# A change to a kernel

A Trainium2 kernel in Tile. Each change is traced through the code before it is run; then its result is given, and at the end why.

## The inputs

From the reference program:

~~~python
kernel_name = 'mk_decoder_postln_d1_seqx_r2_0d2d95'
~~~

The reference program's inputs, by name, type and shape:

~~~text
x: float32 [8, 512, 512]
ctx_1024: float32 [8, 512, 512]
mask_BxS2_bf1: bool [8, 512]
L0_attn_ln_w: float32 [512]
L0_attn_ln_b: float32 [512]
L0_attn_in_proj_w: float32 [512, 2048]
L0_attn_conv_w: float32 [1024, 4]
L0_attn_conv_b: float32 [1024]
L0_attn_x_proj_w: float32 [1024, 64]
L0_attn_dt_proj_w: float32 [32, 1024]
L0_attn_dt_proj_b: float32 [1024]
L0_attn_A_log: float32 [1024, 16]
L0_attn_D_param: float32 [1024]
L0_attn_out_proj_w: float32 [1024, 512]
L0_attn_res_scale: float32 [1]
L0_xattn_Wq: float32 [512, 512]
L0_xattn_bq: float32 [512]
L0_xattn_Wk: float32 [512, 512]
L0_xattn_bk: float32 [512]
L0_xattn_Wv: float32 [512, 512]
L0_xattn_bv: float32 [512]
L0_xattn_Wo: float32 [512, 512]
L0_xattn_bo: float32 [512]
L0_ffn_wg: float32 [32, 512]
L0_ffn_w1: float32 [32, 512, 512]
L0_ffn_w2: float32 [32, 512, 512]
L0_ffn_w3: float32 [32, 512, 512]
L0_ffn_sw1: float32 [512, 512]
L0_ffn_sw2: float32 [512, 512]
L0_ffn_sw3: float32 [512, 512]
~~~

## The kernel

This version passes the check below. Parts that the changes do not touch are left out, as marked.

~~~python
from contextlib import ExitStack
import concourse.bass as bass
import concourse.tile as tile
from concourse import mybir
from concourse.masks import make_identity
F32 = mybir.dt.float32
I32 = mybir.dt.int32
U8 = mybir.dt.uint8
AF = mybir.ActivationFunctionType
ALU = mybir.AluOpType
AX = mybir.AxisListType
PSUM = bass.MemoryType.PSUM
DRAM = bass.MemoryType.DRAM
P = 128
B, S, D = 8, 512, 512
DC = D // P
EPS = 1e-5
LN_EXP = "natural_log_exp_and_others"
DI = 1024
NST = 16
RANK = 32
CC = DI // P
T = 256
NT_ = T // P
NG = 4
HP = P // 2
NPB = 3
NH = 16
HD = 32
SC = S // P
E = 32
K = 4
G = 8
EG = E // G
LG = 4
N = B * S
CAP = int(1.25 * N * K / E)
SLOTS = E * CAP
CJ = CAP // P
HALF = CAP // 2
ROW = D + E + 1
def rsqrt(nc, pool, var, n, name):
    v = pool.tile([P, n], F32, tag=f"{name}v")
    nc.vector.tensor_scalar(v, var, EPS, None, ALU.add)
    r = pool.tile([P, n], F32, tag=f"{name}r")
    nc.scalar.activation(r, v, AF.Ln)
    nc.scalar.activation(r, r, AF.Exp, scale=-0.5)
    m = pool.tile([P, n], F32, tag=f"{name}m")
# ... lines 49 to 51 left out
    o = pool.tile([P, n], F32, tag=f"{name}o")
    nc.vector.tensor_tensor(o, r, m, ALU.mult)
    return o
def layernorm(nc, pool, tiles, outs, name):
    n = len(tiles)
    mv = pool.tile([P, n, 2], F32, tag=f"{name}mv")
    for j, t in enumerate(tiles):
        st = pool.tile([P, 6], F32, tag=f"{name}st")
        nc.vector.bn_stats(st, t)
        nc.vector.bn_aggr(mv[:, j, :], st)
    r = rsqrt(nc, pool, mv[:, :, 1], n, name)
    less = pool.tile([P, n], F32, tag=f"{name}less")
    nc.vector.scalar_tensor_tensor(less, mv[:, :, 0], -1.0, r, ALU.mult, ALU.mult)
    for j, (t, o) in enumerate(zip(tiles, outs)):
        nc.scalar.activation(o, t, AF.Identity, bias=less[:, j : j + 1], scale=r[:, j : j + 1])
def layers(ctx, tc, a, x1d, filld, based, xbuf):
    nc = tc.nc
    cp = ctx.enter_context(tc.tile_pool(name="l_const", bufs=1))
    sm = ctx.enter_context(tc.tile_pool(name="l_small", bufs=2))
    gm = ctx.enter_context(tc.tile_pool(name="l_gate", bufs=1))
    p1 = ctx.enter_context(tc.tile_pool(name="l_p1", bufs=1))
    p2 = ctx.enter_context(tc.tile_pool(name="l_p2", bufs=2))
    p3 = ctx.enter_context(tc.tile_pool(name="l_p3", bufs=2))
    bcp = ctx.enter_context(tc.tile_pool(name="l_bc", bufs=4))
    dp = ctx.enter_context(tc.tile_pool(name="l_dram", bufs=2, space=DRAM))
    psm = ctx.enter_context(tc.tile_pool(name="l_psm", bufs=2, space=PSUM))
    psy = ctx.enter_context(tc.tile_pool(name="l_psy", bufs=1, space=PSUM))
    pss = ctx.enter_context(tc.tile_pool(name="l_pss", bufs=2, space=PSUM))
    pso = ctx.enter_context(tc.tile_pool(name="l_pso", bufs=1, space=PSUM))
    ident = cp.tile([P, P], F32, name="l_ident")
    make_identity(nc, ident)
    twice = cp.tile([P, HP], F32, name="l_twice")
    nc.vector.tensor_tensor(twice, ident[:, 0:HP], ident[:, HP:P], ALU.add)
    def const(name, shape, src):
        t = cp.tile(shape, F32, name=f"l_{name}")
        nc.sync.dma_start(t, src)
        return t
    def rows(w):
        return w.rearrange("(c p) f -> p c f", p=P)
    lnw = const("lnw", [P, DC], a["ln_w"])
    lnb = const("lnb", [P, DC], a["ln_b"])
    cw = const("cw", [P, CC, 4], rows(a["conv_w"]))
# ... lines 94 to 97 left out
    dpar = const("dpar", [P, CC], a["D_param"])
    rs = const("rs", [P, 1], a["res_scale"].partition_broadcast(P))
    aneg = cp.tile([P, CC, 2, NST // NG, NG // 2], F32, name="l_aneg")
# ... lines 101 to 110 left out
    conv_tail = cp.tile([P, CC, 3], F32, name="l_conv_tail")
    state = cp.tile([P, CC, NST // NG, NG], F32, name="l_state")
    nothing = cp.tile([P, NG, 1], F32, name="l_nothing")
    nc.gpsimd.memset(nothing, 0.0)
    das = [cp.tile([P, NG, T + 1], F32, name=f"l_da{i}") for i in range(2)]
# ... lines 116 to 121 left out
    bo = const("bo", [P, D], a["bo"].partition_broadcast(P))
    wg = const("wg", [P, DC, E], rows(a["wg"]))
    ones = cp.tile([P, P], F32, name="l_ones")
    nc.gpsimd.memset(ones, 1.0)
    before = cp.tile([P, P], F32, name="l_before")
# ... lines 127 to 129 left out
    lower = cp.tile([P, G, G], F32, name="l_lower")
# ... lines 131 to 139 left out
    early = cp.tile([P, SC, E], F32, name="l_early")
# ... lines 141 to 143 left out
    first = cp.tile([P, SC, E], F32, name="l_first")
    nc.gpsimd.iota(
        first, pattern=[[0, SC], [CAP, E]], base=-SLOTS, channel_multiplier=0, allow_small_or_imprecise_dtypes=True
    )
    taken = cp.tile([P, SC + 1, E], F32, name="l_taken")
    nc.gpsimd.memset(taken, 0.0)
    qas, kas = [], []
    for i in range(NPB):
        qas.append(cp.tile([P, S], F32, name=f"l_qa{i}"))
        kas.append(cp.tile([P, S], F32, name=f"l_ka{i}"))
# ... lines 154 to 156 left out
    va = cp.tile([P, SC, NH // 2, 3 * HD], F32, name="l_va")
    nc.gpsimd.memset(va[:, :, :, HD : 2 * HD], 1.0)
    mu8 = p3.tile([P, D], F32, tag="row", name="mu8").bitcast(U8)[0:B, 0:S]
    nc.sync.dma_start(mu8, a["mask"])
    fl = p3.tile([P, D], F32, tag="row", name="fl")
    nc.vector.tensor_copy(fl[0:B, :], mu8)
    nc.vector.tensor_scalar(fl[0:B, :], fl[0:B, :], -1.0, 1e8, ALU.add, ALU.mult)
    nc.sync.dma_start(filld, fl[0:B, :])
    def big(tag, name):
        return p1.tile([P, SC * (ROW if tag == "s1" else D)], F32, tag=tag, name=name)
    def quad(tag, name):
        return big(tag, name)[:, 0 : DC * S].rearrange("p (c t) -> p c t", c=DC)
    zero = big("s3", "zero")[:, 0:ROW]
    nc.gpsimd.memset(zero, 0.0)
    nc.gpsimd.iota(zero.bitcast(I32)[:, D + E :], pattern=[[0, 1]], base=N, channel_multiplier=1)
    nc.sync.dma_start(based[N : N + P, :], zero[:, 0:D])
    def clear(e):
        nc.sync.dma_start(
            xbuf[e * CAP : (e + 1) * CAP, :].rearrange("(j p) d -> p j d", p=P),
            zero.unsqueeze(1).to_broadcast([P, CJ, ROW]),
        )
    def pieces():
        w_in, w_out = rows(a["in_proj_w"]), rows(a["out_proj_w"])
        xs = [w_in[:, :, 2 * q * P : 2 * (q + 1) * P] for q in range(CC // 2)]
        zs = [w_in[:, :, DI + 2 * q * P : DI + 2 * (q + 1) * P] for q in range(CC // 2)]
        outs = [w_out[:, 2 * q : 2 * q + 2, :] for q in range(CC // 2)]
        n = B * (S // T)
        order = list(xs)
        for i in range(n):
            order += (outs if i else []) + zs + (xs if i + 1 < n else [])
        order += outs
        got = None
        for src in order + [None]:
            nxt = None
            if src is not None:
                nxt = p2.tile([P, 4 * 2 * P], F32, tag="wm", name="wm").rearrange(
                    "p (c f) -> p c f", c=src.shape[1]
                )
                nc.sync.dma_start(nxt, src)
            if got is not None:
                yield got
            got = nxt
    piece = pieces()
    def load_x(b, t, f):
        f["xt"] = xt = p1.tile([P, NT_, D], F32, tag="xt", name="xt")
        nc.sync.dma_start(xt, a["x"][b, t * T : (t + 1) * T, :].rearrange("(j p) d -> p j d", p=P))
    def norm_x(f):
        xt = f["xt"]
        xs = [xt[:, j, :] for j in range(NT_)]
        layernorm(nc, sm, xs, xs, "ln1")
    def flip_x(q, f):
        if q == 0:
            f["xnT"], f["xs"] = p1.tile([P, DC, T], F32, tag="xnT", name="xnT"), {}
        xn, xnT = f["xt"], f["xnT"]
        ps = psm.tile([P, 2, T], F32, tag="mm", name="ps_t")
        for i in range(2):
            dc = 2 * q + i
            for j in range(NT_):
                nc.tensor.transpose(ps[:, i, j * P : (j + 1) * P], xn[:, j, dc * P : (dc + 1) * P], ident)
        def scaled():
            for i in range(2):
                dc = 2 * q + i
                nc.scalar.activation(
                    xnT[:, dc, :], ps[:, i, :], AF.Identity, bias=lnb[:, dc : dc + 1], scale=lnw[:, dc : dc + 1]
                )
        return scaled
    def project(f, name):
        w = next(piece)
        ps = psm.tile([P, 2, T], F32, tag="mm", name=name)
        for i in range(2):
            for dc in range(DC):
                nc.tensor.matmul(
                    ps[:, i, :],
                    w[:, dc, i * P : (i + 1) * P],
                    f["xnT"][:, dc, :],
                    start=(dc == 0),
                    stop=(dc == DC - 1),
                )
        return ps
    def convolve(t, q, f):
        c0 = 2 * q
        ps = project(f, "ps_x")
        def first_tap():
            xp = p1.tile([P, 2, T + 3], F32, tag="xp", name="xp")
            if t == 0:
                nc.gpsimd.memset(xp[:, :, 0:3], 0.0)
            else:
                nc.gpsimd.tensor_copy(xp[:, :, 0:3], conv_tail[:, c0 : c0 + 2, :])
            nc.scalar.copy(xp[:, :, 3:], ps)
            if t < S // T - 1:
                nc.gpsimd.tensor_copy(conv_tail[:, c0 : c0 + 2, :], xp[:, :, T : T + 3])
            f["xs"][q] = xs = p2.tile([P, 2, T], F32, tag="xs", name="xs", bufs=6)
            for i in range(2):
                c = c0 + i
                nc.scalar.activation(
                    xs[:, i, :], xp[:, i, 0:T], AF.Identity, bias=cb[:, c : c + 1], scale=cw[:, c, 0:1]
                )
            def other_taps():
                for i in range(2):
                    acc = xs[:, i, :]
                    for k in range(1, 4):
                        nc.vector.scalar_tensor_tensor(
                            acc, xp[:, i, k : k + T], cw[:, c0 + i, k : k + 1], acc, ALU.mult, ALU.add
                        )
            return other_taps
        return first_tap
    def gate_x(q, f):
        if q == 0:
            f["zs"] = p1.tile([P, CC, T], F32, tag="zs", name="zs")
        ps = project(f, "ps_z")
        return lambda: nc.scalar.copy(f["zs"][:, 2 * q : 2 * q + 2, :], ps) and None
    def silu(*tiles):
        for v in tiles:
            tc.keep_in_program_order(nc.scalar.activation(v, v, AF.Silu))
        tc.keep_in_program_order(nc.scalar.preload_act_table_set(LN_EXP))
    def x_proj(f):
        psd = psm.tile([P, 2, T], F32, tag="mm", name="ps_d")
        for c in range(CC):
            nc.tensor.matmul(
                psd[0:64, 0, :], w_x[:, c, :], f["xs"][c // 2][:, c % 2, :], start=(c == 0), stop=(c == CC - 1)
            )
        def spill():
            f["xd"] = xd = p1.tile([64, T], F32, tag="xd", name="xd")
            nc.scalar.copy(xd, psd[0:64, 0, :])
            f["scr"] = scr = dp.tile([2 * NST, T], F32, tag="scr", name="scr")
            nc.sync.dma_start(scr, xd[RANK : RANK + 2 * NST, :])
        return spill
    def bcast(f, g):
        got = []
        for r0 in (g * NG, NST + g * NG):
            t = bcp.tile([P, NG // 2, T], F32, tag="bc", name="bc")
            for r in range(2):
                n0 = r0 + r * NG // 2
                nc.sync.dma_start(
                    t[r * HP : (r + 1) * HP], f["scr"][n0 : n0 + NG // 2, :].partition_broadcast(HP)
                )
            got.append(t.unsqueeze(1).to_broadcast([P, 2, NG // 2, T]))
        return got
    def prepare(q, f):
        ps = psm.tile([P, 2, T], F32, tag="mm", name="ps_dt")
        for i in range(2):
            c = 2 * q + i
            nc.tensor.matmul(
                ps[:, i, :], w_dt[:, c * P : (c + 1) * P], f["xd"][0:RANK, :], start=True, stop=True
            )
        def exponentials():
            u = p1.tile([P, 2, T], F32, tag="u", name="u")
            dt = p1.tile([P, 2, T], F32, tag="dt", name="dt")
            for i in range(2):
                c = 2 * q + i
                nc.scalar.activation(u[:, i, :], ps[:, i, :], AF.Abs, bias=b_dt[:, c : c + 1])
                nc.scalar.activation(dt[:, i, :], ps[:, i, :], AF.Relu, bias=b_dt[:, c : c + 1])
            nc.scalar.activation(u, u, AF.Exp, scale=-1.0)
            l = p1.tile([P, 2, T], F32, tag="l", name="l")
            nc.scalar.activation(l, u, AF.Ln, bias=1.0)
            w = dtx = p1.tile([P, 2, T], F32, tag="dtx", name="dtx")
            nc.scalar.activation(w, u, AF.Identity, bias=1.0)
            def both():
                nc.vector.scalar_tensor_tensor(w, w, -1.0, u, ALU.add, ALU.subtract)
                nc.vector.tensor_tensor(l, l, w, ALU.subtract)
                nc.vector.tensor_tensor(dt, dt, l, ALU.add)
                nc.vector.tensor_tensor(dtx, dt, f["xs"][q], ALU.mult)
                for i in range(2):
                    c = 2 * q + i
                    nc.scalar.activation(
                        f["xs"][q][:, i, :], f["xs"][q][:, i, :], AF.Identity, scale=dpar[:, c : c + 1]
                    )
                f["ready", q] = []
                for src in (dt, dtx):
                    to = p2.tile([P, 2, 2, T], F32, tag=f"both{len(f['ready', q])}", name="both")
                    for r in range(2):
                        for j in range(2):
                            nc.sync.dma_start(to[r * HP : (r + 1) * HP, :, j, :], src[j * HP : (j + 1) * HP])
                    f["ready", q].append(to)
            return both
        return exponentials
    def decays(c, g, dt, da):
        for n in range(NG):
            j, m = n // 2, n % 2
            nc.scalar.activation(da[:, n, 1:], dt[:, c % 2, j, :], AF.Exp, scale=aneg[:, c, j, g, m : m + 1])
    def carry(t, c, g):
        last = state[:, c, g].unsqueeze(2)
        h = p3.tile([P, NG, T + 1], F32, tag="h", name="h", bufs=4)
        nc.scalar.copy(h[:, :, 0:1], last if t else nothing)
        return h
    def scan(t, c, g, dtx, bc, da, h):
        steps = h.rearrange("p (j m) t -> p j m t", j=2)[:, :, :, 1:]
        nc.vector.tensor_tensor(
            steps, dtx[:, c % 2].unsqueeze(2).to_broadcast([P, 2, NG // 2, T]), bc[0], ALU.mult
        )
        flat = h.rearrange("p n t -> p (n t)")
        nc.vector.tensor_tensor_scan(flat, da.rearrange("p n t -> p (n t)"), flat, 0.0, ALU.mult, ALU.add)
        if t < S // T - 1:
            nc.vector.tensor_copy(state[:, c, g].unsqueeze(2), h[:, :, T : T + 1])
    def collect(c, g, h, bc, py, f):
        if g == 0:
            for j in range(2):
                nc.tensor.matmul(
                    py[j * HP : (j + 1) * HP, c % 2, :],
                    ident[:, j * HP : (j + 1) * HP],
                    f["xs"][c // 2][:, c % 2, :],
                    start=(c % 2 == 0),
                    stop=False,
                )
        steps = h.rearrange("p (j m) t -> p j m t", j=2)[:, :, :, 1:]
        nc.vector.tensor_tensor(steps, steps, bc[1], ALU.mult)
        for m in range(NG // 2):
            for j in range(2):
                s = (g, m, c % 2)
                nc.tensor.matmul(
                    py[j * HP : (j + 1) * HP, c % 2, :],
                    twice,
                    h[:, j * 2 + m, 1:],
# ... lines 370 to 372 left out
    def gated(q, f, py):
        f["xs"].pop(q)
        pair = f["zs"][:, 2 * q : 2 * q + 2, :]
        nc.vector.tensor_tensor(pair, pair, py, ALU.mult)
    def twice_x(b, t, f):
        f["o"] = o = p1.tile([P, NT_, D], F32, tag="xt", name="o")
        nc.sync.dma_start(o, a["x"][b, t * T : (t + 1) * T, :].rearrange("(j p) d -> p j d", p=P))
        nc.scalar.mul(o, o, 2.0)
    def back(half, b, t, f):
        if half == 0:
            f["po"] = [psm.tile([P, D], F32, tag="mm", name="po") for j in range(NT_)]
        yg, o, pos = f["zs"], f["o"], f["po"]
        for q in range(half * CC // 4, (half + 1) * CC // 4):
            w = next(piece)
            for j in range(NT_):
                for i in range(2):
                    c = 2 * q + i
                    nc.tensor.matmul(
                        pos[j], yg[:, c, j * P : (j + 1) * P], w[:, i, :], start=(c == 0), stop=(c == CC - 1)
                    )
        if half == 0:
            return
        def norm():
            outs = [o[:, j, :] for j in range(NT_)]
            for j in range(NT_):
                nc.vector.scalar_tensor_tensor(outs[j], pos[j], rs, outs[j], ALU.mult, ALU.add)
            layernorm(nc, sm, outs, outs, "ln2")
            r0 = b * S + t * T
            nc.sync.dma_start(x1d[r0 : r0 + T, :].rearrange("(j p) d -> p j d", p=P), o)
        return norm
    loaded = {}
    def load(name):
        loaded[name] = w = p2.tile([P, DC, D], F32, tag="wa", name="wa")
        nc.sync.dma_start(w, rows(a[name]))
    def new(shape, name):
        return gm.tile([P, SC, *shape], F32, tag=name, name=name)
    def wide(t, shape):
        return t.to_broadcast([P, SC, *shape])
    def pick(b, x2t, x2T, st):
        pl = psm.tile([P, SC, E], F32, tag="mm", name="ps_l")
        for j in range(SC):
            for dc in range(DC):
                nc.tensor.matmul(
                    pl[:, j, :], x2T[:, dc, j * P : (j + 1) * P], wg[:, dc, :], start=(dc == 0), stop=(dc == DC - 1)
                )
        return lambda: choose(b, x2t, pl, st)
    def choose(b, x2t, pl, st):
        m1 = new([1], "g_m1")
        nc.vector.tensor_reduce(m1, pl, AX.X, ALU.max)
        sc = new([E], "g_sc")
        nc.vector.tensor_tensor(sc, pl, wide(m1, [E]), ALU.subtract)
        nc.scalar.activation(sc, sc, AF.Exp)
        nc.vector.tensor_reduce(m1, sc, AX.X, ALU.add)
        nc.vector.reciprocal(m1, m1)
        nc.vector.tensor_tensor(sc, sc, wide(m1, [E]), ALU.mult)
        gs = new([G], "g_gs")
        nc.vector.tensor_reduce(gs.unsqueeze(3), sc.rearrange("p j (g e) -> p j g e", g=G), AX.X, ALU.max)
        rank = new([G], "g_rank")
        square = [P, SC, G, G]
        other = gs.unsqueeze(2).to_broadcast(square)
        own = gs.unsqueeze(3).to_broadcast(square)
        eq = gm.tile(square, F32, tag="g_eq", name="g_eq")
        nc.vector.tensor_tensor(eq, other, own, ALU.is_equal)
        nc.vector.tensor_tensor(eq, eq, lower.unsqueeze(1).to_broadcast(square), ALU.mult)
        gt = gm.tile(square, F32, tag="g_gt", name="g_gt")
        nc.vector.tensor_tensor(gt, other, own, ALU.is_gt)
        nc.vector.tensor_tensor(gt, gt, eq, ALU.add)
        nc.vector.tensor_reduce(rank.unsqueeze(3), gt, AX.X, ALU.add)
        nc.vector.tensor_scalar(rank, rank, float(LG), None, ALU.is_lt)
        kept = rank.unsqueeze(3).to_broadcast([P, SC, G, EG])
        work = new([E], "g_work")
        w4 = work.rearrange("p j (g e) -> p j g e", g=G)
        nc.vector.tensor_tensor(w4, sc.rearrange("p j (g e) -> p j g e", g=G), kept, ALU.mult)
        nc.vector.tensor_scalar(rank, rank, -1.0, None, ALU.add)
        nc.vector.tensor_tensor(w4, w4, kept, ALU.add)
        picked = []
        w = new([K], "g_w")
        for k in range(K):
            nc.vector.tensor_reduce(w[:, :, k : k + 1], work, AX.X, ALU.max)
            oh = gm.tile([P, SC, E], F32, tag=f"g_oh{k}", name="g_oh")
            nc.vector.tensor_tensor(
                oh, work, wide(w[:, :, k : k + 1], [E]), ALU.is_equal
            )
            nc.vector.tensor_tensor(oh, oh, early, ALU.mult)
            m2 = new([1], "g_m2")
            nc.vector.tensor_reduce(m2, oh, AX.X, ALU.max)
# ... lines 459 to 476 left out
    def place(picked, any_, st):
        flat = any_.rearrange("p j e -> p (j e)")
        pbn = psm.tile([P, 2, SC * E], F32, tag="mm", name="ps_b")
        pb, pn = pbn[:, 0, :], pbn[:, 1, :]
        nc.tensor.matmul(pb, before, flat, start=True, stop=True)
        nc.tensor.matmul(pn, ones, flat, start=True, stop=True)
        return lambda: locate(picked, pb, pn, st)
    def locate(picked, pb, pn, st):
        for j in range(SC):
            nc.vector.tensor_tensor(taken[:, j + 1, :], taken[:, j, :], pn[:, j * E : (j + 1) * E], ALU.add)
        pos = new([E], "g_sc")
# ... lines 488 to 499 left out
        st["dest"] = dest = gm.tile([P, SC, K], I32, tag="g_dest", name="dest")
        nc.vector.tensor_scalar(dest, ds_, float(SLOTS), None, ALU.add)
    def send(j, st):
        for k in range(K):
            put = nc.gpsimd.indirect_dma_start(
                out=xbuf,
                out_offset=bass.IndirectOffsetOnAxis(ap=st["dest"][:, j, k : k + 1], axis=0),
                in_=st["x2t"][:, j, :],
                in_offset=None,
                bounds_check=SLOTS - 1,
                oob_is_err=False,
            )
            tc.declare_no_dep(put.ins, group="slots", reason="other slots")
            tc.add_to_no_dep_group("slots", put.ins)
    def units(b):
        st = {}
        todo = []
        def unit(weight):
            return lambda fn: todo.append((weight, fn, False))
        @unit(0)
        def _():
            load("Wv")
            st["cT"] = cT = quad("s2", "cT")
            nc.sync.dma_start(cT, rows(a["ctx"][b]))
            st["mk"] = mk = p1.tile([P, S], U8, tag="mk", name="mk")
            nc.sync.dma_start(mk, a["mask"][b : b + 1, :].to_broadcast([P, S]))
            st["x1T"] = quad("s1", "x1T")
        def fetch(j):
            st["xr", j] = xr = p2.tile([P, D], F32, tag="xr", name="xr")
            nc.sync.dma_start(xr, x1d[b * S + j * P : b * S + (j + 1) * P, :])
        def flip(j):
            xr = st.pop(("xr", j))
            if j + 1 < SC:
                fetch(j + 1)
            ps = psm.tile([P, DC, P], F32, tag="mm", name="ps_tr")
            for dc in range(DC):
                nc.tensor.transpose(ps[:, dc, :], xr[:, dc * P : (dc + 1) * P], ident)
            return lambda: nc.scalar.copy(st["x1T"][:, :, j * P : (j + 1) * P], ps) and None
        def dense(lhs, rhs):
            ps = psm.tile([P, S], F32, tag="mm", name="ps_p")
            for dc in range(DC):
                nc.tensor.matmul(ps, lhs(dc), rhs(dc), start=(dc == 0), stop=(dc == DC - 1))
            return ps
        def values(pc):
            if pc == 0:
                load("Wk")
            w, cT = loaded["Wv"], st["cT"]
            ps = dense(lambda dc: cT[:, dc, pc * P : (pc + 1) * P], lambda dc: w[:, dc, :])
            return lambda: nc.scalar.copy(
                va[:, pc].rearrange("p i (j d) -> p i j d", d=HD)[:, :, 0:3:2, :],
                ps.rearrange("p (i j d) -> p i j d", j=2, d=HD),
            ) and None
        def keys(oc):
            if oc == 0:
                load("Wq")
                st["kT"] = quad("s4", "kT")
            w, cT = loaded["Wk"], st["cT"]
            ps = dense(lambda dc: w[:, dc, oc * P : (oc + 1) * P], lambda dc: cT[:, dc, :])
            return lambda: nc.vector.scalar_tensor_tensor(
                st["kT"][:, oc, :], ps, bk[:, oc : oc + 1], st["mk"], ALU.add, ALU.mult
            ) and None
        def queries(oc):
            if oc == 0:
                load("Wo")
                st["qT"] = quad("s3", "qT")
            w, x1T = loaded["Wq"], st["x1T"]
            ps = dense(lambda dc: w[:, dc, oc * P : (oc + 1) * P], lambda dc: x1T[:, dc, :])
            return lambda: nc.scalar.activation(
                st["qT"][:, oc, :], ps, AF.Identity, bias=bq[:, oc : oc + 1], scale=HD**-0.5
            ) and None
        def spread(i):
            n = (b * NH // 2 + i) % NPB
            st[i] = qa, ka = qas[n], kas[n]
            for j in range(2):
                r0, r1 = (i % 2) * 2 * HD + j * HD, j * 2 * HD
                nc.sync.dma_start(qa[r1 : r1 + HD, :], st["qT"][r0 : r0 + HD, i // 2, :])
                nc.sync.dma_start(ka[r1 : r1 + HD, :], st["kT"][r0 : r0 + HD, i // 2, :])
                nc.sync.dma_start(ka[r1 + HD : r1 + HD + 1, :], filld[b : b + 1, :])
        def maximum(i, lt):
            qa, ka = st[i]
            if lt == 0:
                st["mx", i] = p2.tile([P, SC, 2], F32, tag="mx", name="mx")
            ps = pss.tile([P, 2, S], F32, tag="sc", name="ps_s")
            for j in range(2):
                r = slice(j * 2 * HD, j * 2 * HD + HD + 1)
                nc.tensor.matmul(ps[:, j, :], qa[r, lt * P : (lt + 1) * P], ka[r, :], start=True, stop=True)
            mx = st["mx", i]
            return lambda: nc.vector.tensor_reduce(mx[:, lt, :].unsqueeze(2), ps, AX.X, ALU.max) and None
        def negate(i):
            mx = st.pop(("mx", i))
            pm = psm.tile([P, S], F32, tag="mm", name="ps_m")
            for lt in range(SC):
                nc.tensor.transpose(pm[0:2, lt * P : (lt + 1) * P], mx[:, lt, :], ident)
            def put():
                nm = p3.tile([P, D], F32, tag="row", name="nm")
                nc.scalar.mul(nm[0:2, :], pm[0:2, :], -1.0)
                for j in range(2):
                    r0 = j * 2 * HD + HD + 1
                    nc.sync.dma_start(st[i][0][r0 : r0 + 1, :], nm[j : j + 1, :])
            return put
        def weigh(i, kc):
            qa, ka = st[i]
            ps = pss.tile([P, 2, S], F32, tag="sc", name="ps_t")
            for j in range(2):
                r = slice(j * 2 * HD, j * 2 * HD + HD + 2)
                nc.tensor.matmul(ps[:, j, :], ka[r, kc * P : (kc + 1) * P], qa[r, :], start=True, stop=True)
            def exponentials():
                st["eT", i, kc] = eT = p2.tile([P, 2, S], F32, tag="eT", name="eT")
                nc.scalar.activation(eT, ps, AF.Exp)
            return exponentials
        def gather(i, kc):
            if kc == 0:
                st["po"] = pso.tile([P, S], F32, tag="po", name="po")
# ... lines 613 to 625 left out
            def split():
                raw = p3.tile([P, D], F32, tag="row", name="raw")
                nc.scalar.copy(raw, po)
                if i % 2 == 0:
                    st["total"] = p1.tile([P, S], F32, tag="total", name="total")
                attT, total, oc = st["attT"], st["total"], i // 2
                for j in range(2):
                    r0, r1 = (0, HD) if j == 0 else (3 * HD, 2 * HD)
                    to = slice((i % 2) * 2 * HD + j * HD, (i % 2) * 2 * HD + (j + 1) * HD)
                    nc.sync.dma_start(attT[to, oc, :], raw[r0 : r0 + HD, :])
                    nc.sync.dma_start(total[to, :], raw[r1 : r1 + HD, :])
            return split
        def divide(oc):
            attT, total = st["attT"], st["total"]
            r = p3.tile([P, D], F32, tag="row", name="r")
            nc.scalar.activation(r, total, AF.Ln)
            nc.scalar.activation(r, r, AF.Exp, scale=-1.0)
            nc.vector.tensor_tensor(total, total, r, ALU.mult)
            nc.vector.scalar_tensor_tensor(total, total, -2.0, r, ALU.add, ALU.mult)
            nc.vector.scalar_tensor_tensor(
                attT[:, oc, :], attT[:, oc, :], -1.0, total, ALU.mult, ALU.mult
            )
        def output(lt):
            if lt == 0:
                st["x2t"] = big("s1", "x2t").rearrange("p (j r) -> p j r", j=SC)
                st["x2"] = [st["x2t"][:, j, 0:D] for j in range(SC)]
            xr = st.pop(("xr", lt))
            if lt + 1 < SC:
                fetch(lt + 1)
            w, attT = loaded["Wo"], st["attT"]
            pp = dense(lambda dc: attT[:, dc, lt * P : (lt + 1) * P], lambda dc: w[:, dc, :])
            def add_up():
                nc.vector.tensor_tensor(xr, pp, xr, ALU.add)
                nc.vector.tensor_tensor(st["x2"][lt], xr, bo, ALU.add)
                if lt == SC - 1:
                    layernorm(nc, sm, st["x2"], st["x2"], "ln3")
            return add_up
        def flip2(j):
            if j == 0:
                load("sw3")
                st["x2T"] = quad("s4", "x2T")
            ps = psm.tile([P, DC, P], F32, tag="mm", name="ps_tr")
            for dc in range(DC):
                nc.tensor.transpose(ps[:, dc, :], st["x2"][j][:, dc * P : (dc + 1) * P], ident)
            return lambda: nc.scalar.copy(st["x2T"][:, :, j * P : (j + 1) * P], ps) and None
        def hidden(name, ic):
            x2T = st["x2T"]
            if name == "sw1" and ic == 0:
                st["hT"] = quad("s3", "hT")
            if name == "sw3" and ic == 0:
                load("sw2")
            w, hT = loaded[name], st["hT"]
            ps = dense(lambda dc: w[:, dc, ic * P : (ic + 1) * P], lambda dc: x2T[:, dc, :])
            def use():
                if name == "sw3":
                    nc.vector.tensor_tensor(hT[:, ic, :], hT[:, ic, :], ps, ALU.mult)
                    return
                nc.scalar.copy(hT[:, ic, :], ps)
                if ic == DC - 1:
                    silu(hT)
            return use
        def shared(j):
            w, hT = loaded["sw2"], st["hT"]
            pz = dense(lambda dc: hT[:, dc, j * P : (j + 1) * P], lambda dc: w[:, dc, :])
            def out():
                z = p3.tile([P, D], F32, tag="row", name="z")
                nc.vector.tensor_tensor(z, pz, st["x2"][j], ALU.add)
                r0 = b * S + j * P
                nc.sync.dma_start(based[r0 : r0 + P, :], z)
            return out
        def add(weight, fn, *args, dry=False):
            todo.append((weight, lambda: fn(*args), dry))
        for j in range(SC):
            add(3.4, values, j)
        for j in range(DC):
            add(3.4, keys, j)
            if j == 2:
                add(0, fetch, 0)
        for j in range(SC):
            add(0.5, flip, j)
        for j in range(DC):
            add(3.4, queries, j, dry=(j == 0))
        add(0, spread, 0)
        add(0, spread, 1)
        pairs, ahead = NH // 2, SC + 2
        late = []
        def max_at(m):
            if late:
                add(0.4, negate, late.pop())
            if m < pairs * SC:
                add(0.9, maximum, m // SC, m % SC)
                if m % SC == SC - 1:
                    late.append(m // SC)
        for m in range(ahead):
            max_at(m)
        add(0, load, "sw1")
        for n in range(pairs * SC + 4):
            i, k = n // SC, n % SC
            if k == 0 and i + 2 < pairs:
                add(0, spread, i + 2)
            max_at(n + ahead)
            if i < pairs:
                add(0.9, weigh, i, k)
            if 0 < n <= pairs * SC:
                add(0.9, gather, (n - 1) // SC, (n - 1) % SC)
            if n > 3 and (n - 3) % (2 * SC) == 0:
                add(0, divide, (n - 3) // (2 * SC) - 1, dry=(n > pairs * SC))
        add(0, fetch, 0)
        for lt in range(SC):
            add(3.4, output, lt)
        for j in range(SC):
            add(0.5, flip2, j, dry=(j == 0))
        for ic in range(DC):
            add(3.4, hidden, "sw1", ic, dry=(ic == 0))
            if ic == 0:
                add(1.5, lambda: pick(b, st["x2t"], st["x2T"], st))
        for ic in range(DC):
            add(3.4, hidden, "sw3", ic)
            if ic == (2 if b == B - 1 else 3):
                add(0.5, lambda: place(*st["picked"], st))
        sends = [(0, send, j, st) for j in range(SC)]
        if b == B - 1:
            for part in sends:
                add(*part)
        for j in range(SC):
            add(3.4, shared, j, dry=(j == 0))
            if b < B - 1:
                add(*sends[j])
        return todo
    load("Wo")
    rep = p3.tile([P, D], F32, tag="row", name="rep")
    psb = psm.tile([P, D], F32, tag="mm", name="ps_bo")
    for dc in range(DC):
# ... lines 759 to 761 left out
        )
    nc.vector.tensor_tensor(bo, bo, psb, ALU.add)
    chunks = [(b, t) for b in range(B) for t in range(S // T)]
    steps = [(q, g, i) for q in range(CC // 2) for g in range(NST // NG) for i in range(2)]
    left = []
    def settle():
        got = [part() for part in left]
        left[:] = [x for x in got if x]
    def dry():
        while left:
            settle()
    def do(fn, *args, first=False):
        if first:
            dry()
        rest = fn(*args)
        settle()
        if rest:
            left.append(rest)
    def work(k):
        front = 6.9 if k in (1, 2) else 3.4 if 3 <= k < 7 or k in (12, 15, 18, 21, 24) else 1.0 if k in (11, 26) else 0.0
        return 1.2 + front
    f = {}
    load_x(0, 0, f)
    norm_x(f)
    for q in range(DC // 2):
        do(flip_x, q, f)
    for q in range(CC // 2):
        do(convolve, 0, q, f, first=(q == 0))
    dry()
    silu(*f["xs"].values())
    do(x_proj, f)
    dry()
    do(prepare, 0, f)
    dry()
    bc, n = bcast(f, 0), 0
    decays(0, 0, f["ready", 0][0], das[0])
    old, side = None, []
    for i, (b, t) in enumerate(chunks):
        nf = {}
        after = chunks[i + 1] if i + 1 < len(chunks) else None
        if t == 0 and b:
            side, spent = units(b - 1), 0.0
            own = [work(k) for k in range(len(steps))] * 2
            whole = sum(own) + sum(x[0] for x in side)
        py = None
        for k, (q, g, ci) in enumerate(steps):
            if ci == 0:
                if (q, g) != (CC // 2 - 1, NST // NG - 1):
                    bcn = bcast(f, (g + 1) % (NST // NG))
                else:
                    bcn = bcast(nf, 0) if after else None
            h = carry(t, 2 * q + ci, g)
            if k + 1 < len(steps) or after:
                nq, ng, ni = steps[(k + 1) % len(steps)]
                decays(2 * nq + ni, ng, (f if k + 1 < len(steps) else nf)["ready", nq][0], das[(n + 1) % 2])
            scan(t, 2 * q + ci, g, f["ready", q][1], bc, das[n % 2], h)
            n += 1
            if k % 8 == 0:
                if k:
                    gated(q - 1, f, py)
                elif old:
                    gated(CC // 2 - 1, old[2], old[3])
                py = psy.tile([P, 2, T], F32, tag="py", name="py")
            if k == 0 and old:
                twice_x(*old[:3])
            if k in (1, 2) and old:
                do(back, k - 1, *old[:3], first=True)
            if 3 <= k < 7:
                do(gate_x, k - 3, f, first=(k == 3))
            if k == 7:
                dry()
                silu(f["zs"])
            if k % 8 == 3:
                if q + 1 < CC // 2:
                    do(prepare, q + 1, f)
                elif after:
                    do(prepare, 0, nf)
            if after:
                if k == 5:
                    load_x(*after, nf)
                if k == 9:
                    norm_x(nf)
                if k == 11:
                    for j in range(DC // 2):
                        do(flip_x, j, nf)
                if k in (12, 15, 18, 21):
                    do(convolve, after[1], (k - 12) // 3, nf, first=(k == 12))
                if k == 23:
                    dry()
                    silu(*nf["xs"].values())
                if k == 24:
                    do(x_proj, nf)
            if side and (k >= 3 or t and k == 0):
                at = t * len(steps) + k + 1
                while side and spent + sum(own[:at]) <= whole * at / len(own):
                    w, fn, alone = side.pop(0)
                    spent += w
                    do(fn, first=alone)
            settle()
            collect(2 * q + ci, g, h, bc, py, f)
            if ci == 1:
                bc = bcn
            if i < 2 and k % 2:
                clear(i * E // 2 + k // 2)
        while t and side:
            _, fn, alone = side.pop(0)
            do(fn, first=alone)
        old = (b, t, f, py)
        f = nf
    gated(CC // 2 - 1, old[2], old[3])
    twice_x(*old[:3])
    for j in range(2):
        do(back, j, *old[:3], first=True)
    dry()
    for _, fn, alone in units(B - 1):
        do(fn, first=alone)
    dry()
def experts(ctx, tc, a, xbuf, based):
    nc = tc.nc
    cp = ctx.enter_context(tc.tile_pool(name="e_const", bufs=1))
    wp = ctx.enter_context(tc.tile_pool(name="e_w", bufs=2))
    p2 = ctx.enter_context(tc.tile_pool(name="e_p2", bufs=2))
    psh = ctx.enter_context(tc.tile_pool(name="e_psh", bufs=4, space=PSUM))
    pst = ctx.enter_context(tc.tile_pool(name="e_pst", bufs=2, space=PSUM))
    pso = ctx.enter_context(tc.tile_pool(name="e_pso", bufs=2, space=PSUM))
    ident = cp.tile([P, P], F32, name="e_ident")
    make_identity(nc, ident)
    def load(e):
        got = []
        xe = p2.tile([P, CJ, ROW], F32, tag="xe", name="xe")
        nc.sync.dma_start(xe, xbuf[e * CAP : (e + 1) * CAP, :].rearrange("(j p) d -> p j d", p=P))
        got.append(xe)
        for n in ("w1", "w3", "w2"):
            w = wp.tile([P, DC, D], F32, tag=n, name=n)
            nc.sync.dma_start(w, a[n][e].rearrange("(c p) f -> p c f", p=P))
            got.append(w)
        return got
    nxt = load(0)
    for e in range(E):
        xe, w1, w3, w2 = nxt
        nxt = load(e + 1) if e + 1 < E else None
        xT = p2.tile([P, DC, CAP], F32, tag="xT", name="xT")
        for j in range(CJ):
            ps = pst.tile([P, D], F32, tag="tr", name="ps_t")
# ... lines 906 to 908 left out
        hT = p2.tile([P, DC, CAP], F32, tag="hT", name="hT")
        for ic in range(DC):
            for hf in range(2):
                cols = slice(hf * HALF, (hf + 1) * HALF)
                p_1 = psh.tile([P, HALF], F32, tag="h", name="ps_h1")
# ... lines 914 to 917 left out
                p_3 = psh.tile([P, HALF], F32, tag="h", name="ps_h3")
# ... lines 919 to 924 left out
        for j in range(CJ):
            po = pso.tile([P, D], F32, tag="po", name="po")
# ... lines 927 to 930 left out
            y = p2.tile([P, D], F32, tag="y", name="y", bufs=2 * CJ)
# ... lines 932 to 940 left out
def finish(ctx, tc, based, out):
    nc = tc.nc
    sm = ctx.enter_context(tc.tile_pool(name="c_small", bufs=4))
    pp = ctx.enter_context(tc.tile_pool(name="c_p", bufs=4))
    tc.keep_in_program_order(nc.scalar.preload_act_table_set(LN_EXP))
    for i in range(B):
        rows = slice(i * S, (i + 1) * S)
        acc = pp.tile([P, SC, D], F32, tag="acc", name="acc")
        nc.sync.dma_start(acc, based[rows, :].rearrange("(j p) d -> p j d", p=P))
        o = pp.tile([P, SC, D], F32, tag="o", name="o")
        layernorm(nc, sm, [acc[:, j, :] for j in range(SC)], [o[:, j, :] for j in range(SC)], "ln4")
        nc.scalar.dma_start(out[rows, :].rearrange("(j p) d -> p j d", p=P), o)
def program(tc, a, out):
    nc = tc.nc
    with tc.tile_pool(name="dram", bufs=1, space=DRAM) as dram:
        x1d = dram.tile([N, D], F32, name="x1d")
        filld = dram.tile([B, S], F32, name="filld")
        based = dram.tile([N + P, D], F32, name="based")
        xbuf = dram.tile([SLOTS, ROW], F32, name="xbuf")
# ... lines 960 to 966 left out
def kernel(**inputs):
# ... lines 968 to 971 left out
    def cols(v):
        return v.reshape(-1, P).T
# ... lines 974 to 981 left out
    for name, v in inputs.items():
# ... lines 983 to 985 left out
        args[short] = nc.dram_tensor(f"in_{short}", v.shape, mybir.dt.from_np(v.dtype), kind="ExternalInput").ap()
    out = nc.dram_tensor("out", (N, D), F32, kind="ExternalOutput").ap()
# ... lines 988 to 992 left out
~~~

## The check

Each version is built for the chip and then run in the instruction-level simulator with its race detector on. The run must end, and the outputs must be finite and agree with the reference within bounds. A version can fail by a data race, a semaphore race, a deadlock, NaN or inf, wrong values, a read of memory that it has not written, or a refusal by the build. The simulator fills memory that was never written with NaN and refuses most reads of bytes that still belong to an earlier tile. Tile gives a tile its slot at its first write; tiles of one tag take their slots in the order in which the code first writes them, while other ready work may be reordered; a deadlock over slots is found when the kernel is built.

## Change 1, to the kernel above

~~~diff
--- before.py
+++ after.py
@@ -175,6 +175,11 @@
             xbuf[e * CAP : (e + 1) * CAP, :].rearrange("(j p) d -> p j d", p=P),
             zero.unsqueeze(1).to_broadcast([P, CJ, ROW]),
         )
+    def add_to(out, in_):
+        nc.gpsimd.dma_start(out=out, in_=in_, accum_op=ALU.add)
+    def one_more(out, in_, then):
+        add_to(out, in_)
+        return then
     def pieces():
         w_in, w_out = rows(a["in_proj_w"]), rows(a["out_proj_w"])
         xs = [w_in[:, :, 2 * q * P : 2 * (q + 1) * P] for q in range(CC // 2)]
@@ -238,27 +243,24 @@
         ps = project(f, "ps_x")
         def first_tap():
             xp = p1.tile([P, 2, T + 3], F32, tag="xp", name="xp")
-            if t == 0:
-                nc.gpsimd.memset(xp[:, :, 0:3], 0.0)
-            else:
-                nc.gpsimd.tensor_copy(xp[:, :, 0:3], conv_tail[:, c0 : c0 + 2, :])
+            nc.scalar.copy(xp[:, :, 0:3], conv_tail[:, c0 : c0 + 2, :] if t else nothing[:, 0:2, :].to_broadcast([P, 2, 3]))
             nc.scalar.copy(xp[:, :, 3:], ps)
             if t < S // T - 1:
-                nc.gpsimd.tensor_copy(conv_tail[:, c0 : c0 + 2, :], xp[:, :, T : T + 3])
+                nc.scalar.copy(conv_tail[:, c0 : c0 + 2, :], xp[:, :, T : T + 3])
             f["xs"][q] = xs = p2.tile([P, 2, T], F32, tag="xs", name="xs", bufs=6)
             for i in range(2):
                 c = c0 + i
                 nc.scalar.activation(
                     xs[:, i, :], xp[:, i, 0:T], AF.Identity, bias=cb[:, c : c + 1], scale=cw[:, c, 0:1]
                 )
-            def other_taps():
-                for i in range(2):
-                    acc = xs[:, i, :]
-                    for k in range(1, 4):
-                        nc.vector.scalar_tensor_tensor(
-                            acc, xp[:, i, k : k + T], cw[:, c0 + i, k : k + 1], acc, ALU.mult, ALU.add
-                        )
-            return other_taps
+            return lambda: tap(1, xp, xs)
+        def tap(k, xp, xs):
+            more = p2.tile([P, 2, T], F32, tag="tap", name="tap")
+            for i in range(2):
+                nc.scalar.mul(more[:, i, :], xp[:, i, k : k + T], cw[:, c0 + i, k : k + 1])
+            add_to(xs, more)
+            if k < 3:
+                return lambda: tap(k + 1, xp, xs)
         return first_tap
     def gate_x(q, f):
         if q == 0:
@@ -307,28 +309,27 @@
                 nc.scalar.activation(u[:, i, :], ps[:, i, :], AF.Abs, bias=b_dt[:, c : c + 1])
                 nc.scalar.activation(dt[:, i, :], ps[:, i, :], AF.Relu, bias=b_dt[:, c : c + 1])
             nc.scalar.activation(u, u, AF.Exp, scale=-1.0)
-            l = p1.tile([P, 2, T], F32, tag="l", name="l")
+            l = p2.tile([P, 2, T], F32, tag="tap", name="l")
             nc.scalar.activation(l, u, AF.Ln, bias=1.0)
-            w = dtx = p1.tile([P, 2, T], F32, tag="dtx", name="dtx")
+            w = p1.tile([P, 2, T], F32, tag="w", name="w")
             nc.scalar.activation(w, u, AF.Identity, bias=1.0)
-            def both():
-                nc.vector.scalar_tensor_tensor(w, w, -1.0, u, ALU.add, ALU.subtract)
-                nc.vector.tensor_tensor(l, l, w, ALU.subtract)
-                nc.vector.tensor_tensor(dt, dt, l, ALU.add)
-                nc.vector.tensor_tensor(dtx, dt, f["xs"][q], ALU.mult)
-                for i in range(2):
-                    c = 2 * q + i
-                    nc.scalar.activation(
-                        f["xs"][q][:, i, :], f["xs"][q][:, i, :], AF.Identity, scale=dpar[:, c : c + 1]
-                    )
-                f["ready", q] = []
-                for src in (dt, dtx):
-                    to = p2.tile([P, 2, 2, T], F32, tag=f"both{len(f['ready', q])}", name="both")
-                    for r in range(2):
-                        for j in range(2):
-                            nc.sync.dma_start(to[r * HP : (r + 1) * HP, :, j, :], src[j * HP : (j + 1) * HP])
-                    f["ready", q].append(to)
-            return both
+            nc.scalar.activation(w, w, AF.Identity, scale=-1.0, bias=1.0)
+            add_to(w, u)
+            return lambda: one_more(w, l, lambda: one_more(w, dt, lambda: both(w, u)))
+        def both(dt, dtx):
+            nc.vector.tensor_tensor(dtx, dt, f["xs"][q], ALU.mult)
+            for i in range(2):
+                c = 2 * q + i
+                nc.scalar.activation(
+                    f["xs"][q][:, i, :], f["xs"][q][:, i, :], AF.Identity, scale=dpar[:, c : c + 1]
+                )
+            f["ready", q] = []
+            for src in (dt, dtx):
+                to = p2.tile([P, 2, 2, T], F32, tag=f"both{len(f['ready', q])}", name="both")
+                for r in range(2):
+                    for j in range(2):
+                        nc.sync.dma_start(to[r * HP : (r + 1) * HP, :, j, :], src[j * HP : (j + 1) * HP])
+                f["ready", q].append(to)
         return exponentials
     def decays(c, g, dt, da):
         for n in range(NG):
@@ -374,12 +375,9 @@
         f["xs"].pop(q)
         pair = f["zs"][:, 2 * q : 2 * q + 2, :]
         nc.vector.tensor_tensor(pair, pair, py, ALU.mult)
-    def twice_x(b, t, f):
-        f["o"] = o = p1.tile([P, NT_, D], F32, tag="xt", name="o")
-        nc.sync.dma_start(o, a["x"][b, t * T : (t + 1) * T, :].rearrange("(j p) d -> p j d", p=P))
-        nc.scalar.mul(o, o, 2.0)
     def back(half, b, t, f):
         if half == 0:
+            f["o"] = p1.tile([P, NT_, D], F32, tag="xt", name="o")
             f["po"] = [psm.tile([P, D], F32, tag="mm", name="po") for j in range(NT_)]
         yg, o, pos = f["zs"], f["o"], f["po"]
         for q in range(half * CC // 4, (half + 1) * CC // 4):
@@ -392,14 +390,18 @@
                     )
         if half == 0:
             return
+        x = a["x"][b, t * T : (t + 1) * T, :].rearrange("(j p) d -> p j d", p=P)
+        def scaled():
+            for j in range(NT_):
+                nc.scalar.mul(o[:, j, :], pos[j], rs)
+            add_to(o, x)
+            return lambda: one_more(o, x, norm)
         def norm():
             outs = [o[:, j, :] for j in range(NT_)]
-            for j in range(NT_):
-                nc.vector.scalar_tensor_tensor(outs[j], pos[j], rs, outs[j], ALU.mult, ALU.add)
             layernorm(nc, sm, outs, outs, "ln2")
             r0 = b * S + t * T
             nc.sync.dma_start(x1d[r0 : r0 + T, :].rearrange("(j p) d -> p j d", p=P), o)
-        return norm
+        return scaled
     loaded = {}
     def load(name):
         loaded[name] = w = p2.tile([P, DC, D], F32, tag="wa", name="wa")
@@ -431,10 +433,10 @@
         square = [P, SC, G, G]
         other = gs.unsqueeze(2).to_broadcast(square)
         own = gs.unsqueeze(3).to_broadcast(square)
-        eq = gm.tile(square, F32, tag="g_eq", name="g_eq")
+        both = p3.tile([P, D], F32, tag="row", name="g_eq").rearrange("p (n j g h) -> p n j g h", n=2, j=SC, g=G)
+        eq, gt = both[:, 0], both[:, 1]
         nc.vector.tensor_tensor(eq, other, own, ALU.is_equal)
         nc.vector.tensor_tensor(eq, eq, lower.unsqueeze(1).to_broadcast(square), ALU.mult)
-        gt = gm.tile(square, F32, tag="g_gt", name="g_gt")
         nc.vector.tensor_tensor(gt, other, own, ALU.is_gt)
         nc.vector.tensor_tensor(gt, gt, eq, ALU.add)
         nc.vector.tensor_reduce(rank.unsqueeze(3), gt, AX.X, ALU.add)
@@ -524,9 +526,11 @@
             st["mk"] = mk = p1.tile([P, S], U8, tag="mk", name="mk")
             nc.sync.dma_start(mk, a["mask"][b : b + 1, :].to_broadcast([P, S]))
             st["x1T"] = quad("s1", "x1T")
-        def fetch(j):
+        def fetch(j, more=None):
             st["xr", j] = xr = p2.tile([P, D], F32, tag="xr", name="xr")
             nc.sync.dma_start(xr, x1d[b * S + j * P : b * S + (j + 1) * P, :])
+            if more is not None:
+                add_to(xr, more)
         def flip(j):
             xr = st.pop(("xr", j))
             if j + 1 < SC:
@@ -651,12 +655,11 @@
                 st["x2"] = [st["x2t"][:, j, 0:D] for j in range(SC)]
             xr = st.pop(("xr", lt))
             if lt + 1 < SC:
-                fetch(lt + 1)
+                fetch(lt + 1, bo)
             w, attT = loaded["Wo"], st["attT"]
             pp = dense(lambda dc: attT[:, dc, lt * P : (lt + 1) * P], lambda dc: w[:, dc, :])
             def add_up():
-                nc.vector.tensor_tensor(xr, pp, xr, ALU.add)
-                nc.vector.tensor_tensor(st["x2"][lt], xr, bo, ALU.add)
+                nc.vector.tensor_tensor(st["x2"][lt], pp, xr, ALU.add)
                 if lt == SC - 1:
                     layernorm(nc, sm, st["x2"], st["x2"], "ln3")
             return add_up
@@ -730,7 +733,7 @@
                 add(0.9, gather, (n - 1) // SC, (n - 1) % SC)
             if n > 3 and (n - 3) % (2 * SC) == 0:
                 add(0, divide, (n - 3) // (2 * SC) - 1, dry=(n > pairs * SC))
-        add(0, fetch, 0)
+        add(0, fetch, 0, bo)
         for lt in range(SC):
             add(3.4, output, lt)
         for j in range(SC):
@@ -778,7 +781,7 @@
         if rest:
             left.append(rest)
     def work(k):
-        front = 6.9 if k in (1, 2) else 3.4 if 3 <= k < 7 or k in (12, 15, 18, 21, 24) else 1.0 if k in (11, 26) else 0.0
+        front = 6.9 if k in (1, 2) else 3.4 if 3 <= k < 7 or k in (10, 13, 16, 19, 24) else 1.0 if k % 8 in (1, 3) else 0.0
         return 1.2 + front
     f = {}
     load_x(0, 0, f)
@@ -786,7 +789,7 @@
     for q in range(DC // 2):
         do(flip_x, q, f)
     for q in range(CC // 2):
-        do(convolve, 0, q, f, first=(q == 0))
+        do(convolve, 0, q, f, first=True)
     dry()
     silu(*f["xs"].values())
     do(x_proj, f)
@@ -822,8 +825,6 @@
                 elif old:
                     gated(CC // 2 - 1, old[2], old[3])
                 py = psy.tile([P, 2, T], F32, tag="py", name="py")
-            if k == 0 and old:
-                twice_x(*old[:3])
             if k in (1, 2) and old:
                 do(back, k - 1, *old[:3], first=True)
             if 3 <= k < 7:
@@ -839,13 +840,13 @@
             if after:
                 if k == 5:
                     load_x(*after, nf)
+                if k == 7:
+                    norm_x(nf)
                 if k == 9:
-                    norm_x(nf)
-                if k == 11:
                     for j in range(DC // 2):
                         do(flip_x, j, nf)
-                if k in (12, 15, 18, 21):
-                    do(convolve, after[1], (k - 12) // 3, nf, first=(k == 12))
+                if k in (10, 13, 16, 19):
+                    do(convolve, after[1], (k - 10) // 3, nf, first=(k == 10))
                 if k == 23:
                     dry()
                     silu(*nf["xs"].values())
@@ -869,7 +870,6 @@
         old = (b, t, f, py)
         f = nf
     gated(CC // 2 - 1, old[2], old[3])
-    twice_x(*old[:3])
     for j in range(2):
         do(back, j, *old[:3], first=True)
     dry()
~~~

### Trace

1. The hunks in order.
 - New helpers: `add_to` (a GpSimd DMA with `accum_op=ALU.add`) and `one_more`.
 - `first_tap`: three GpSimd ops become ScalarE copies touching `xp`, `conv_tail` and `nothing`. The VectorE taps become `tap(k)`: ScalarE `mul` into tag `tap` (`p2`, 2 slots), then an accumulate into `xs`.
 - `prepare`: `l` moves to tag `tap`, `dtx` becomes tag `w`, softplus is built by accumulates into `w`, and `u` is reused as dtx.
 - `twice_x` is removed. `back` makes `o` (tag `xt`), scales `pos` into it and adds `x` twice.
 - `choose`: `eq` and `gt` become halves of one `row` tile.
 - `fetch` can add `bo`, and `add_up` loses one add.
 - Main loop: `work`, prologue `first=True`, and norm/flip/convolve moved to k = 7, 9, and 10, 13, 16, 19.

2. `add_to`: are the operands legal? The Trainium skill's DMA page ties accumulate to SWDGE, so issue from GpSimd is right. Destinations are `xs`, `w`, `o`, `xr`, all SBUF. Sources are SBUF, or DRAM `a["x"]`. No PSUM and no cast (all F32). Each destination names each element once. The page warns that a second accumulate or plain write to the same bytes must wait for the first one's semaphore. Each of these is an ordinary tile access, so the tracked write-after-write dependency makes that wait. The only exemption, `tc.declare_no_dep(put.ins, group="slots", ...)`, is joined by `put.ins` alone.

3. `nc.scalar.copy(xp[:, :, 0:3], conv_tail[...] if t else nothing[:, 0:2, :].to_broadcast([P, 2, 3]))`. `nothing` is [P, 4, 1], so the slice is [P, 2, 1] and broadcasts to [P, 2, 3]. It is zeroed by `nc.gpsimd.memset(nothing, 0.0)`. For t = 1, `conv_tail` was written at t = 0 under `t < S // T - 1`. Every byte of `xp` (0:3 and 3:259) is written before a tap reads it.

4. Tap arithmetic. `xs` = w0·x + cb, then k = 1, 2, 3 add `xp[:, i, k:k+T]·cw[k]`; `if k < 3` stops after 3. The sum matches the old one. `nc.scalar.mul` with a [P, 1] operand is an ACTIVATE scale, which the ScalarE page allows as a per-partition pointer. The languages' example shows only a constant for this wrapper, so a small doubt stays.

5. Can `xp` (one slot) be rewritten while a tap still has to be emitted? A chain takes four settles: first_tap, tap 1, 2, 3. At k = 10, the convolve's first_tap runs in the end settle. At k = 11, `do(prepare)` settles tap 1 and the end settle runs tap 2. At k = 12, the end settle runs tap 3. For k = 13: first_tap at 13, tap 1 at 14, tap 2 at 15, and tap 3 in the settle inside `do` at 16, before the k = 16 first_tap. The same holds from 16 to 19. For 19: first_tap at the end of 19, taps at 20, 21, 22; `dry()` at 23 precedes `silu`. Side units only add settles. In the prologue, `first=True` drains each chain before the next one. `xp` is never needed by a later-emitted tap.

6. Tag `tap` with two slots: can `l` be held across two newer tiles? At k = 11 the emission is m1, then m2 and `l`; at k = 12 it is m3, then `one_more(w, l)`. m3 takes m2's slot after its accumulate, and `l` has its own. At 19 `do(prepare)` comes first, so the convolve's settle emits `l`; `l` is read in the next settle, before any tap. At most one tap tile comes between the birth and read of `l`, so no cycle.

7. Softplus. Old: c = ((1+u)−1)−u, l − c, dt + that. New: w = 1+u; `scale=-1.0, bias=1.0` gives 1−(1+u); adding u gives −c; adding `l` gives l − c; adding `dt` gives the same value. `one_more(w, l, lambda: one_more(w, dt, lambda: both(w, u)))` returns its inner lambda uncalled, so one settle per stage. Then `dtx` overwrites `u`; Tile orders this after the reads of `u`.

8. Does `both` run before `f["ready", q]` is read? Four settles are needed: exponentials, add l, add dt, both. Prepare at k = 3: end of 3, then gate at 4, end of 4, gate at 5; first read in the decays at k = 7. At 11: end of 11, end of 12, convolve at 13, end of 13; read at 15. At 19: convolve at 19, end of 19, end of 20, end of 21; read at 23. At 27: ends of 27, 28, 29, 30; `decays` at k = 31 reads `nf["ready", 0]`, exactly after the fourth. No KeyError. The prologue uses `dry()`.

9. `xs` has 6 slots. The next chunk's convolves now write at k = 10, 13, 16, 19. Four old tiles leave two free slots for the first two. The third needs xs 0, last read by `collect` at k = 1; the fourth needs xs 1, last read at k = 9. Both reads are emitted earlier. `xnT` is rewritten at k = 9, after gate_x at 3 to 6. `xd` is still rewritten at 24, after prepare 3 at 19.

10. Tag `xt` has one slot. `o` is first written in `scaled` at the end of k = 2; the `dry()` in `gate_x` with `first=True` at k = 3 runs `one_more` and `norm`, storing to `x1d`. `load_x` at k = 5 follows, norm at 7, flip at 9. Both halves of `o` are written by `nc.scalar.mul(o[:, j, :], pos[j], rs)` before the adds. The value is rs·pos + x + x, which is rs·pos + 2x up to rounding.

11. PSUM `mm`, two slots. The `po` pair is held from k = 1; its reader `scaled` is emitted at the end of 2, and side units start at k >= 3 or at k = 0 for t = 1, drained by `first=True`. Elsewhere `do` allocates one tile and then settles every earlier reader, so two suffice. Later links of the long chains hold no PSUM.

12. `choose`: 2·4·8·8 = 512 = D, so the rearrange fits. `eq` and `gt` are written and consumed in the same printed run, with no other `row` tile between. Lines 459 to 476 are left out; they are not guessed at.

13. `fetch(lt + 1, bo)`: xr 2 is first written in code before `add_up(0)` is emitted, with two `xr` slots. Could the new accumulate close a cycle? `add_up(0)` needs pp 0 and xr 0 with its accumulate, all emitted earlier; none needs xr 2. Other ready work may be scheduled ahead of the blocked load, and the accumulate into xr 2 merely follows that load. `flip` calls `fetch(j + 1)` without `bo`, so attention input is unchanged. Every output row gets `bo` once: `add(0, fetch, 0, bo)` and lt + 1 = 1..3. `bo` is completed before the loop.

14. Space: `l` −2048, `tap` +4096, `w` replaces `dtx`, `g_eq` and `g_gt` −2048. Net zero bytes per partition.

15. `work` only changes the pacing; `while t and side` still empties the list. The x1d store of chunk (b−1, 1) is emitted at k = 3 before the side unit calls of that step.

16. Weighing: no fault was found. The riskiest access is the repeated accumulate into `xs` and `w`, closed by tracked dependencies on ordinary tiles and by the settle counts of steps 5 and 8. Remaining doubt lies in builder details of the accumulate DMA and the pointer `mul`. The forecast is that the version passes.

Verdict before the run: it passes the check (chance of passing: 83 in 100).

### Result

The version produced NaN or inf.

~~~text
NonfiniteError: ps_m_3151 has 256 nan elements, 25%
~~~

## Trying a fix

`ps_m_3151` is `pm` in `negate`; 256 of its 1024 elements are two heads times one 128-column block, so one `mx[:, lt, :]` was unwritten. `max_at(4)` lists `negate(0)` right after `maximum(0, 3)`. `do` calls `negate` before `settle()`, so the transpose is emitted before that block's `tensor_reduce`; only a step end between the two units could separate them. The new `work` moves this. At b = 1, k = 18 the budget is 5.725·19 − 63.4 = 45.375, leaving spent at 45.5; at k = 19 it is 46.5, admitting `maximum(0, 3)` and then `negate(0)` at 46.4. Before, they fell at k = 18 and 19. The unpaced last `units` has the same slip, likely hidden by old slot contents. Listing the next `maximum` first supplies the settle everywhere; pacing numbers would not.

~~~diff
--- before.py
+++ after.py
@@ -714,10 +714,10 @@
         late = []
         def max_at(m):
+            if m < pairs * SC:
+                add(0.9, maximum, m // SC, m % SC)
             if late:
                 add(0.4, negate, late.pop())
-            if m < pairs * SC:
-                add(0.9, maximum, m // SC, m % SC)
-                if m % SC == SC - 1:
-                    late.append(m // SC)
+            if m < pairs * SC and m % SC == SC - 1:
+                late.append(m // SC)
         for m in range(ahead):
             max_at(m)
~~~

Now `do(maximum, 1, 0)` settles the reduce of block 3 before `negate(0)` transposes it, under any pacing. Later pairs also have `weigh` and `gather` between. The new `mx` tile is first written after those transposes, so two slots suffice; each `ps_s` reader is still settled by the next unit, and `put` precedes `weigh(i, 0)`. No space is added. A second fault hidden behind the NaN, among the accumulates or left-out lines, is the remaining risk. Chance of passing: 88 in 100.

The patched version passed the check.

The run confirms that emitting the reduction first removes the NaN; it was not run on a chip. The patch cures the fault and gives up nothing of the change; `negate(0)` to `negate(6)` each only move one unit later. "supplies the settle everywhere" is false for `negate(7)`: no maximum follows, and `weigh` and `gather` supply it. "first written after those transposes" is false at b = 1: `maximum(1, 0)` brings spent to 47.3, above 46.5, so `negate(0)` waits for k = 20. The slots still suffice.

## Why change 1 failed

Tracked dependencies follow the order in which the code emits accesses, so a read emitted first does not wait for a later write. In the paced steps of the kernel first shown, the step-end `settle()` kept these two units apart, through where the pacing fell. In its closing `units(B - 1)` loop nothing did: `negate(0)` read the column too early there as well, and that kernel passed the check all the same. A chip would also read the column before it is written. Arbitrary bits there can be NaN or spoil the exponentials; a modest finite shift would cancel in the division.

The trace in hindsight. Step 15 went wrong: "`work` only changes the pacing". It took pacing to be harmless and checked only that the list empties and that the x1d store comes first. Step 5's "Side units only add settles" is true, but step 8's care about settle counts was never applied to side units that read each other's output. Printed code was enough: `rest = fn(*args)` stands before `settle()`, and `for m in range(ahead)` puts `negate(0)` straight after `maximum(0, 3)`. Adding up the weights against `whole * at / len(own)` would then have shown both in one step. In the patched version `maximum(1, 0)` stands between them, in the closing `units(B - 1)` loop too.

To carry over. When a change alters the weights that pace deferred work, recompute which units share a step, and check that each unit reading a predecessor's deferred write has a settle or `dry()` between them whatever the pacing.
